# A change to a kernel

A Trainium2 kernel in Tile. Each change is traced through the code before it is run; then its result is given, and at the end why.

## The inputs

From the reference program:

~~~python
kernel_name = 'mk_cond_resid_d4_seqx_r4_20ee24'
~~~

The reference program's inputs, by name, type and shape:

~~~text
x: float32 [4, 512, 512]
cond_2048: float32 [4, 512]
L0_cond_W_emb: float32 [512, 1024]
L0_cond_b_emb: float32 [1024]
L0_cond_g_norm: float32 [512]
L0_cond_W_qkv: float32 [512, 1536]
L0_cond_g_q: float32 [32]
L0_cond_g_k: float32 [32]
L0_cond_W_out: float32 [512, 512]
L1_cond_W_ih: float32 [512, 1536]
L1_cond_W_hh: float32 [512, 1536]
L1_cond_b_ih: float32 [1536]
L1_cond_b_hh: float32 [1536]
L3_cond_b: float32 [512]
~~~

## The kernel

This version passes the check below. Parts that the changes do not touch are left out, as marked.

~~~python
from contextlib import ExitStack
import concourse.bass as bass
import concourse.tile as tile
from concourse import mybir
from concourse.masks import make_identity
F16 = mybir.dt.float16
F32 = mybir.dt.float32
I32 = mybir.dt.int32
AF = mybir.ActivationFunctionType
ALU = mybir.AluOpType
AX = mybir.AxisListType
ENG = mybir.EngineType
B, T, D, H = 4, 512, 512, 16
P = 128
NB = T // 32
# ... lines 16 to 19 left out
PE_SLOT = 1150
SLOT0, NS0 = 1300, 64
OFF2 = 120
WARM = 384
GI_T = 2
PR0 = {k: (-180, 2) for k in ("LK", "S", "TP", "AV")}
PR0["RL"] = (-140, 0)
PR = dict(LX=(86, 0), XH=(-226, 0), Q=(-27, 0), R=(-389, 0), ON=(-294, 0),
          TO=(-110, 0), WO=(-65, 0), GI=(-82, 0), C1=(489, 0),
# ... lines 29 to 35 stand in the diff
        self.name, self.deps, self.chunks, self.stages = name, list(deps), list(chunks), list(stages)
        self.acq, self.rel, self.settle = list(acq), list(rel), settle
        self.after = list(after)
        self.prio = prio
        self.ci = 0
        self.si = 0
        self.started = False
        self.pe_step = None
        self.next_stage = None
        self.done = None
        self.stage_lag = stage_lag or [1] * len(self.stages)
class Queue:
    def __init__(self, caps):
        self.free = dict(caps)
        self.pending = []
        self.step = 0
    def add(self, tasks):
        self.pending = sorted(self.pending + list(tasks), key=lambda t: t.prio)
    def _ready(self, t):
        return (all(d.done is not None and d.done <= self.step for d in t.deps)
                and all(d.started for d in t.after))
    def _start(self, t):
# ... lines 58 to 62 left out
        for tag in t.acq:
            need[tag] = need.get(tag, 0) + 1
        if any(self.free[tag] < n for tag, n in need.items()):
            return False
        for tag in t.acq:
# ... lines 68 to 70 left out
    def _finish_chunks(self, t):
        t.pe_step = self.step
        t.next_stage = self.step + (t.stage_lag[0] if t.stages else 0)
        if not t.stages:
            self._complete(t)
    def _complete(self, t):
        t.done = self.step + t.settle
        for tag in t.rel:
            self.free[tag] += 1
    def head(self, budget):
        left = dict(budget)
        for t in self.pending:
            if t.done is not None:
                continue
            if not t.chunks and not t.started and self._start(t):
                t.pe_step = self.step
                t.next_stage = self.step
                if not t.stages:
                    self._complete(t)
                    continue
            if t.started and t.ci >= len(t.chunks) and t.si < len(t.stages) and t.next_stage <= self.step:
                ops = t.stages[t.si]
                cost = {}
                for e, c, _ in ops:
                    cost[e] = cost.get(e, 0) + c
                if all(left.get(e, 1e9) >= c or left.get(e) == budget.get(e) for e, c in cost.items()):
# ... lines 97 to 101 left out
                    if t.si == len(t.stages):
# ... lines 103 to 106 left out
    def pe(self, budget):
        left = budget
        self.cols = 0
        for t in self.pending:
            if t.done is not None or t.ci >= len(t.chunks):
# ... lines 112 to 114 left out
            while t.ci < len(t.chunks) and t.chunks[t.ci][0] <= left:
                c, fn = t.chunks[t.ci]
                fn()
                left -= c
                self.cols += COLS.get(c, 512)
                t.ci += 1
            if t.ci == len(t.chunks):
# ... lines 122 to 124 left out
    def flush(self, until, budget=1e9, fill=None, hook={}):
        n = 0
        while not all(t.done is not None and t.done <= self.step for t in until):
            self.head({})
            used = self.pe(budget)
            if fill:
                fill(used)
            self.step += 1
            n += 1
            if n in hook:
                hook[n]()
            assert n < 10000, [t.name for t in until if t.done is None]
def body(ctx, tc, x, cond, W_emb, b_emb, g_norm, W_qkv, g_q, g_k, W_out, W_ih, W_hh, b_ih, b_hh, L3_b, out):
    nc = tc.nc
    PS = bass.MemoryType.PSUM
    cst = ctx.enter_context(tc.tile_pool(name="cst", bufs=1))
# ... lines 141 to 147 left out
    def pm(name):
        return pb.tile([P, 512], F32, name=name, tag="m", bufs=2)
    ident = cst.tile([P, P], F32, name="ident")
    make_identity(nc, ident)
    wsI = cst.tile([P, P], F32, name="wsI")
    nc.vector.tensor_scalar(wsI, ident, WS, 1.0, ALU.mult, ALU.mult)
    bones = cst.tile([P, 32], F32, name="bones")
    nc.vector.memset(bones, 0.0)
    nc.vector.tensor_reduce(bones[:, 0:4], ident.rearrange("p (q s) -> p q s", q=4), AX.X, ALU.add)
    brow = cst.tile([P, 1], F32, name="brow")
    nc.vector.tensor_reduce(brow, ident.rearrange("p (q s) -> p q s", q=4)[:, :, 4:8], AX.XY, ALU.add)
    rows = cst.tile([34, P], F32, name="rows")
    VT = cst.tile([P, 34], F32, name="VT")
    gnT, beT, l3T = VT[:, 0:4], VT[:, 4:12], VT[:, 12:16]
    condT = VT[:, 16:32].rearrange("p (b j) -> p j b", j=4)
    gkk = cst.tile([P, 1], F32, name="gkk")
    def load_rows():
        nc.sync.dma_start(rows[16:32, :], cond.rearrange("b (j p) -> (b j) p", p=P))
        nc.sync.dma_start(rows[0:4, :], g_norm.rearrange("(j p) -> j p", p=P))
        nc.sync.dma_start(rows[4:12, :], b_emb.rearrange("(j p) -> j p", p=P))
        nc.sync.dma_start(rows[12:16, :], L3_b.rearrange("(j p) -> j p", p=P))
        for n, g in ((32, g_q), (33, g_k)):
            nc.sync.dma_start(rows[n:n + 1, :].rearrange("o (q s) -> o q s", q=4),
                              g.unsqueeze(0).unsqueeze(0).to_broadcast([1, 4, 32]))
        pvt = pm("pvt")
        nc.tensor.transpose(pvt[:, 0:34], rows, ident[0:34, 0:34])
# ... lines 174 to 178 left out
    RS = cst.tile([P, NB], F32, name="RS")
    Whi = cst.tile([P, 4, 3, D], F16, name="Whi")
    Wlo = cst.tile([P, 4, 3, D], F16, name="Wlo")
    V = cst.tile([P, 16, D], F32, name="V")
    bias = cst.tile([P, 3, D], F32, name="bias")
    bhn = cst.tile([P, P], F32, name="bhn")
    zz = cst.tile([P, 512], F16, name="zz")
    ZT = [cst.tile([P, 2, 16, 4], F32, name=f"ZT{i}") for i in range(2)]
    D0 = [cst.tile([P, 16, 2], F32, name=f"D0{i}") for i in range(2)]
    BT = [cst.tile([P, 4, 8, 4], F16, name=f"BT{i}") for i in range(2)]
# ... lines 189 to 197 left out
    def keep_warm(n, to=None):
# ... lines 199 to 202 left out
    KD = drm.tile([2, 4, P, B, T], F16, name="KD")
    XD = [drm.tile([P, 2, 4, B, P], F16, name=f"XD{k}") for k in range(4)]
    WD = {n: drm.tile([P, 2, 4, D], F16, name=f"WD{n}") for n in ("o", "q", "r", "z", "n")}
    GD = [drm.tile([4, B, 32, 3, P], F32, name=f"GD{i}") for i in range(NB)]
# ... lines 207 to 233 left out
    EARLY = ("rt", "QS", "qh", "ql", "sq", "rv", "rq", "mx", "nb", "ls", "rqs", "nrq")
    ear = ctx.enter_context(tc.tile_pool(name="ear", bufs=1))
    def at(name, shape, dt=F32, bufs=1, tag=None):
        return (ear if name in EARLY else att).tile(shape, dt, name=name, tag=tag or name, bufs=bufs)
    def x_rows(i):
        return x[:, 32 * i:32 * i + 32, :]
    def load_x(i):
        xb = at("xb", [P, D], bufs=3)
        nc.sync.dma_start(xb, x_rows(i))
        return xb
    def transpose4(dst, src, js=range(4)):
        for j in js:
            nc.tensor.transpose(dst[:, 128 * j:128 * j + 128], src[:, 128 * j:128 * j + 128], ident)
    def ab(t):
        return t.rearrange("p j b -> p (j b)").unsqueeze(2).to_broadcast([P, 16, 32])
    def lt(name, shape, dt=F32, bufs=1, tag=None):
        return lat.tile(shape, dt, name=name, tag=tag or name, bufs=bufs)
    KSC, WSC = {}, {}
    def load_ks(c):
        ks = ksp.tile([96, 2, B, T], F16, name="KS", tag="KS", bufs=3)
        for part, src in ((0, 0), (1, 1), (2, 0)):
            nc.sync.dma_start(ks[32 * part:32 * part + 32],
                              KD[src, c // 2, 64 * (c % 2):64 * (c % 2) + 64].rearrange("(q d) b t -> d q b t", q=2))
        return ks
    WR = {}
    def load_w(n):
        WR[n] = lt(f"WR{n}", [P, 2, 4, D], F16)
# ... lines 261 to 267 stand in the diff
        s = {}
        def add(name, h=0, **k):
            pr = (PR0, PR1)[i] if i < 2 else PR
            p, dp = pr[name[:2] if name[:2] in pr else name[0]]
            t = Task(name, prio=100 * i + p + dp * h + (OFF2 if i == 2 and p < 0 else 0), **k)
            tl.append(t)
            return t
        def ldx():
            s["xb"] = load_x(i)
        def ldxh():
            XN_[i // 4] = at("xhl", [P, 2, 4, B, P], F16)
            nc.sync.dma_start(XN_[i // 4], XD[i // 4])
        if not first:
            LX = add(f"LX{i}", acq=[] if pre_q else ["xb"], stages=[[("DMA", 0, ldx)]], settle=3)
        if i == 2 or (i > 2 and i % 4 == 0):
            XT_[i // 4] = add(f"XH{i}", deps=[XT_[i // 4 - 1]] if i > 2 else [], acq=["xhl"], stages=[[("DMA", 0, ldxh)]], settle=4)
        def turn(dst, src, tag="m"):
            def piece(j):
                def f():
                    if j == 0:
                        s[dst] = pb.tile([P, 512], F32, name="pt_", tag=tag, bufs=2)
                    transpose4(s[dst], s[src], (j,))
# ... lines 290 to 292 left out
        def qch(j, part):
            def f():
                if j == 0 and part == 0:
                    s["pq"] = pm("pq")
                for n in range(2 * part, 2 * part + 2):
                        a, wi, k = MMS[n]
                        xa = s[("xh", "xl")[a]] if pre_q else XN_[i // 4][:, a]
                        xa = xa[:, k, :, 32 * (i % 4):32 * (i % 4) + 32]
                        o = s["pq"][:, 128 * j:128 * j + 128].rearrange("p (b t) -> p b t", b=4)
                        nc.tensor.matmul(o, (s["wq"] if pre_q else WR["q"])[:, wi, k, 128 * j:128 * j + 128], xa, start=(n == 0), stop=(n == 11))
            return f
        def qs0():
            s["qh"] = at("qh", [P, 4, P], F16)
            s["sq"] = at("sq", [P, 4, P])
            f4 = s["pq"].rearrange("p (j t) -> p j t", j=4)
            nc.scalar.activation(s["qh"], f4, AF.Copy, scale=IWS)
            nc.scalar.activation(s["sq"], f4, AF.Square, scale=IWS)
        def qs1():
            s["ql"] = at("ql", [P, 4, P], F16)
# ... lines 312 to 318 stand in the diff
                part, q = n // 4, n % 4
                src = ("qh", "qh", "ql")[part]
                nc.sync.dma_start(s["QS"][32 * part:32 * part + 32, :, q, :], s[src][32 * q:32 * q + 32])
        if not pre_q:
            Q = add(f"Q{i}", deps=[XT_[i // 4]] + last["R"], acq=["m", "q", "QS"], chunks=[(111, qch(j, u)) for j in range(4) for u in range(6)],
                    stages=[[("ACT", 960, qs0)], [("DVE", 600, qs1), ("DMA", 0, qs2)]], rel=["m"] + (["xhl"] if i % 4 == 3 else []))
        def rch():
            s["pr"] = pm("pr")
# ... lines 327 to 329 left out
        def rs0():
            v = at("rv", [P, 16])
            rt = at("rt", [P, 4, 32])
            nc.vector.transpose(rt.rearrange("p j r -> p (j r)"), s["pr"][:, 0:128])
            nc.vector.tensor_scalar(v.rearrange("p (j q) -> p j q", j=4), rt[:, :, 0:4], 1.0 / 32, EPS, ALU.mult, ALU.add)
            rq = at("rq", [P, 16])
            s["mx"] = at("mx", [P, 16], bufs=3)
            s["nb"] = at("nb", [P, 16], bufs=3)
            s["ls"] = at("ls", [P, 16], bufs=3)
# ... lines 339 to 342 left out
        def rs1():
            rq = s["rs"][0]
            s["rqs"] = at("rqs", [P, 16], bufs=3)
            nc.gpsimd.tensor_scalar(s["rqs"], rq, 1.0 / KS_SCALE, 1.0, ALU.mult, ALU.mult)
            s["nrq"] = at("nrq", [P, 16], bufs=3)
            nc.gpsimd.tensor_scalar(s["nrq"], rq, -1.0 / KS_SCALE, 1.0, ALU.mult, ALU.mult)
        if pre_q:
            R = Task(f"R{i}")
            R.started, R.done = True, 0
            for tag in ("xb", "QS", "L"):
                q_.free[tag] -= 1
        else:
            R = add(f"R{i}", deps=[Q], acq=["m", "L"], chunks=[(330, rch)], stages=[[("DVE", 410, rs0), ("Pool", 4800, lambda: None)]], rel=["m", "q"], settle=2)
        last["R"] = [R]
        s["ks"], s["PX"], s["PT"] = {}, {}, {}
        def ldk(j):
            def f():
                s["ks"][j] = load_ks(j)
# ... lines 361 to 366 left out
        def sch(j, q, u):
            def f():
                if u == 0:
                    s[("s", j, q)] = pb.tile([P, 512], F32, name="ps", tag="s", bufs=2)
                t = s[("s", j, q)]
                for b in (2 * u, 2 * u + 1):
                    nc.tensor.matmul(t[32 * b:32 * b + 32, :], s["QS"][:, j, q, 32 * b:32 * b + 32],
                                     s["ks"][2 * j + q // 2][:, q % 2, b, :], start=True, stop=True, skip_group_check=True)
            return f
        def smax(j, q):
            def f():
                h = 4 * j + q
                nc.vector.tensor_reduce(s["mx"][:, h:h + 1], s[("s", j, q)], AX.X, ALU.max)
                (nc.vector if first else nc.gpsimd).tensor_tensor(s["nb"][:, h:h + 1], s["mx"][:, h:h + 1], s["nrq"][:, h:h + 1], ALU.mult)
            return f
        def sexp(j, q):
            def f():
                h = 4 * j + q
                pe_ = at("PX", [P, D], bufs=4)
                s["PX"][h] = pe_
                nc.scalar.activation(pe_, s[("s", j, q)], AF.Exp, bias=s["nb"][:, h:h + 1], scale=s["rqs"][:, h:h + 1],
                                     accum_out=s["ls"][:, h:h + 1])
# ... lines 389 to 391 left out
                def f():
                    if j == 0:
                        s[("pt", h)] = pb.tile([P, 512], F32, name="ptp", tag="s" if ps else "m", bufs=2)
                    transpose4(s[("pt", h)], s["PX"][h], (j,))
                return f
            return [(109, piece(j)) for j in range(4)]
        def tps(h):
            def f():
                s["PT"][h] = at("PT", [P, 4, P], bufs=4)
                pt_ = s["PT"][h].rearrange("p k t -> p (k t)")
                if first and h % 2:
                    nc.vector.tensor_copy(pt_, s[("pt", h)])
                else:
                    nc.scalar.activation(pt_, s[("pt", h)], AF.Copy)
            return f
        def avch(h, kt):
            def f():
                if h == 0 and kt == 0:
                    s["po"] = pb.tile([P, 512], F32, name="po", tag="O", bufs=1)
                for b in range(B):
                    nc.tensor.matmul(s["po"][32 * b:32 * b + 32, 32 * h:32 * h + 32],
                                     s["PT"][h][:, kt, 32 * b:32 * b + 32], V[:, 4 * b + kt, 32 * h:32 * h + 32],
                                     start=(kt == 0), stop=(kt == 3), skip_group_check=True)
            return f
        for j in range(4):
            for q in range(4):
                h = 4 * j + q
                if q % 2 == 0:
                    lks[h // 2] = lk = add(f"LK{i}.{h}", h, acq=["KS"], stages=[[("DMA", 0, ldk(h // 2))]], settle=3)
                STask[h] = add(f"S{i}.{h}", h, deps=[R, lk], acq=["s", "P"], after=last["S"], chunks=[(138, sch(j, q, u)) for u in range(2)],
                               stages=[[("DVE", 600, smax(j, q)), ("Pool", 150, lambda: None)], [("ACT", 720, sexp(j, q))]],
                               rel=["s"] + (["KS"] if q % 2 == 1 else []), settle=int(first))
                last["S"] = [STask[h]]
                TPs[h] = add(f"TP{i}.{h}", h, deps=[STask[h]], after=last["TP"], acq=["m", "PT"], chunks=tpch(h),
                             stages=[[("ACT", 490, tps(h))]], rel=["m", "P"], settle=int(first))
                last["TP"] = [TPs[h]]
                dep = [TPs[h]] + ([prev_av] if prev_av else [])
                AVs[h] = add(f"AV{i}.{h}", h, deps=dep, chunks=[(137, avch(h, kt)) for kt in range(4)],
                             acq=["O"] if h == 0 else [], rel=["PT"])
                prev_av = AVs[h]
        def recip():
            s["rl"] = at("rl", [P, 16])
            nc.vector.reciprocal(s["rl"], s["ls"])
        def on():
            recip()
            rl = s["rl"]
            s["o"] = at("o", [P, D])
            nc.vector.tensor_tensor(s["o"].rearrange("p (h d) -> p h d", h=16), s["po"].rearrange("p (h d) -> p h d", h=16),
                                    rl.unsqueeze(2).to_broadcast([P, 16, 32]), ALU.mult)
        def tos():
            s["oh"] = at("oh", [P, 4, P], F16, tag="x1h")
            s["ol"] = at("ol", [P, 4, P], F16, tag="x1l")
            of = s["oh"].rearrange("p j t -> p (j t)")
            nc.scalar.activation(of, s["pto"], AF.Copy)
            nc.vector.tensor_tensor(s["ol"].rearrange("p j t -> p (j t)"), s["pto"], of, ALU.subtract)
        def resid(dst, j, start):
            J = slice(128 * j, 128 * j + 128)
            nc.tensor.matmul(dst[:, J], s["xb"][:, J], wsI, start=start, stop=False)
            nc.tensor.matmul(dst[:, J], s["o"][:, J], wsI, start=False, stop=False)
        def woch(j, part):
            def f():
                if j == 0 and part < 0:
                    s["pw"] = pm("pw")
                if part < 0:
                    resid(s["pw"], j, True)
                for n in range(max(2 * part, 0), 2 * part + 2):
                        a, wi, k = MMS[n]
                        xa = ("oh", "ol")[a]
                        nc.tensor.matmul(s["pw"][:, 128 * j:128 * j + 128], WR["o"][:, wi, k, 128 * j:128 * j + 128],
                                         s[xa][:, k, :], start=False, stop=(n == 11))
            return f
        def wos():
            X1[i] = lt("x1", [P, D], bufs=3)
            s["x1h"] = at("x1h", [P, 4, P], F16)
            nc.scalar.activation(s["x1h"].rearrange("p j t -> p (j t)"), s["pw"], AF.Copy, scale=IWS)
            nc.scalar.activation(X1[i], s["pw"], AF.Copy, scale=IWS)
        def wos1():
            s["x1l"] = at("x1l", [P, 4, P], F16)
            nc.vector.scalar_tensor_tensor(s["x1l"].rearrange("p j t -> p (j t)"), s["pw"], IWS,
                                           s["x1h"].rearrange("p j t -> p (j t)"), ALU.mult, ALU.subtract)
        def chain():
            ON = add(f"ON{i}", deps=[AVs[15]], acq=["o"], stages=[[("DVE", 800, on)]], stage_lag=[1], rel=["O", "QS", "L"])
            TO = add(f"TO{i}", deps=[ON], acq=["m"], chunks=turn("pto", "o"), stages=[[("ACT", 480, tos), ("DVE", 600, lambda: None)]], rel=["m"], settle=1)
            WO = add(f"WO{i}", deps=[TO, LX], acq=["m", "x1"], chunks=[(230 if u < 0 else 111, woch(j, u)) for j in range(4) for u in range(-1, 6)],
                     stages=[[("ACT", 960, wos)], [("DVE", 600, wos1)]], rel=["m", "xb", "o"], settle=1)
            gis = []
            for g, n in enumerate("rzn"):
                def gch(g, n, part):
                    def f():
                        if part == 0:
                            s["pgi" + n] = pm("pgi")
                        c = slice(256 * (part // 12), 256 * (part // 12) + 256)
                        a, wi, k = MMS[part % 12]
                        nc.tensor.matmul(s["pgi" + n][:, c], s[("x1h", "x1l")[a]][:, k, :], WR[n][:, wi, k, c],
                                         start=(part % 12 == 0), stop=(part % 12 == 11))
                    return f
                def gst(g, n):
                    def f():
                        gs = at("gs", [P, 4, P])
                        pj = "p (j q s) -> p q j s"
                        nc.vector.tensor_tensor(gs.rearrange("p q (j s) -> p q j s", j=4), s["pgi" + n].rearrange(pj, j=4, q=4),
                                                bias[:, g].rearrange(pj, j=4, q=4), ALU.add)
                        nc.sync.dma_start(GD[i][:, :, :, g, :].rearrange("q b t c -> (b t) q c"), gs)
                    return f
                gis.append(add(f"GI{i}{n}", deps=[WO], acq=["m", "gi"], chunks=[(108, gch(g, n, p)) for p in range(24)],
                               stages=[[("DVE", 600, gst(g, n))]], rel=["m", "gi"], settle=1))
        if first:
            add("RL0", deps=[STask[15]], stages=[[("DVE", 170, recip)]])
        else:
            chain()
        if not pre_q:
            return tl
        def qall(w, XHL):
            def f():
                s["wq"], (s["xh"], s["xl"]) = w, XHL[0]
                for j in range(4):
                    for u in range(6):
                        qch(j, u)()
            return f
# ... lines 511 to 517 stand in the diff
            for n in "orzn":
                load_w(n)
            nx["ldk"](2)()
            load_w("q")
            nx["lk"][2].started, nx["lk"][2].done = True, q_.step
            q_.free["KS"] -= 1
            rl = s["rl"]
            o = s["o"] = at("o", [P, D])
            pto, pw = pm("pto"), pm("pw")
            ohl = at("ohl", [P, 2, 4, P], F16, tag="xhl")
            oh, ol = ohl[:, 0], ohl[:, 1]
            for j in range(4):
                nc.vector.tensor_tensor(o[:, J[j]].rearrange("p (h d) -> p h d", h=4),
                                        s["po"][:, J[j]].rearrange("p (h d) -> p h d", h=4),
                                        rl[:, 4 * j:4 * j + 4].unsqueeze(2).to_broadcast([P, 4, 32]), ALU.mult)
            for j in range(4):
                nc.tensor.transpose(pto[:, J[j]], o[:, J[j]], ident)
            p4 = pto.rearrange("p (j t) -> p j t", j=4)
            nc.scalar.activation(oh, p4, AF.Copy)
# ... lines 537 to 541 left out
            q_.add(ahead)
            q_.flush(ahead)
            X1[i] = lt("x1", [P, D], bufs=3)
            xh, xl = at("x1h", [P, 4, P], F16), at("x1l", [P, 4, P], F16)
            def wo(j):
                resid(pw, j, True)
                for n, (a, wi, k) in enumerate(MMS[:4] + MMS[8:] + MMS[4:8]):
                    nc.tensor.matmul(pw[:, J[j]], WR["o"][:, wi, k, J[j]], (oh, ol)[a][:, k, :], start=False, stop=(n == 11))
            def x1(j):
                nc.scalar.activation(xh[:, j], pw[:, J[j]], AF.Copy, scale=IWS)
                nc.vector.scalar_tensor_tensor(xl[:, j], pw[:, J[j]], IWS, xh[:, j], ALU.mult, ALU.subtract)
                nc.scalar.activation(X1[i][:, J[j]], pw[:, J[j]], AF.Copy, scale=IWS)
            pg = {}
            def gik(k):
                for n in "rzn":
                    if k == 0:
                        pg[n] = pm("pgn") if n == "n" else pb.tile([P, 512], F32, name="pgi" + n, tag="s", bufs=2)
# ... lines 559 to 564 left out
            x1(0)
            av(0)
            wo(1)
            x1(1)
# ... lines 569 to 572 left out
            x1(2)
            wo(3)
            gik(1)
            x1(3)
# ... lines 577 to 580 left out
            for g, n in enumerate("rzn"):
                gs[n] = at("gs" + n, [P, 4, P], tag=("gs", "PT", "o")[g], bufs=(1, 4, 1)[g])
# ... lines 583 to 585 left out
            for tag in ("QS", "L", "xb"):
                q_.free[tag] += 1
            q_.free["x1"] -= 1
            q_.free["P"] += 3
            for n in range(3):
                for t in nx["heads"][n]:
                    t.started, t.done, t.ci = True, q_.step, len(t.chunks)
            return gs
        return dict(tasks=tl, q=qall, qs=qst, qd=qd, r=rch, rs=rs0, rsn=lambda: rsqrt_ops(*s["rs"], 16, ear, nc.vector),
# ... lines 595 to 597 left out
    with ExitStack() as pre_ctx:
        pre = pre_ctx.enter_context(tc.tile_pool(name="pre", bufs=1))
        pre_ctx.enter_context(tc.manual_schedule(engines={ENG.PE, ENG.DVE, ENG.Activation, ENG.Pool, ENG.SP}))
        def pt(name, shape, dt=F32, bufs=1, tag=None):
            return pre.tile(shape, dt, name=name, tag=tag or name, bufs=bufs)
        def stage(src):
            w = pt("wst", [P, 2, D], bufs=5)
# ... lines 605 to 611 left out
        def load_xp(i):
            XS[i] = pt("xp", [P, D], bufs=8)
# ... lines 614 to 621 left out
        def scale_shift():
            pss = pb.tile([P, 512], F32, name="pss", tag="O", bufs=1)
            nc.tensor.matmul(pss[:, 0:256], zz[:, 0:128], zz[:, 0:256], start=True, stop=True, skip_group_check=True)
            for k in range(4):
                for u in range(4):
                    nc.tensor.matmul(pss[32 * u:32 * u + 4, 0:256], condT[:, k, :],
                                     WE[k][:, u // 2, 256 * (u % 2):256 * (u % 2) + 256],
                                     start=False, stop=(k == 3), skip_group_check=True)
            sr = pt("junk", [P, D])[:, 0:256]
            nc.vector.tensor_copy(sr, pss[:, 0:256])
            pst = pb.tile([P, 512], F32, name="pst", tag="O", bufs=1)
            for v in range(2):
                nc.tensor.transpose(pst[:, 128 * v:128 * v + 128], sr[:, 128 * v:128 * v + 128], ident)
            ss = pt("ss", [P, 8, 4])
            nc.vector.tensor_tensor(ss.rearrange("p (u v) b -> p u v b", u=4),
                                    pst[:, 0:256].rearrange("p (v u r) -> p u v r", v=2, u=4)[:, :, :, 0:4],
                                    beT.rearrange("p (u v) -> p u v", u=4).unsqueeze(3).to_broadcast([P, 4, 2, 4]), ALU.add)
            nc.vector.scalar_tensor_tensor(AC, ss[:, 0:4, :], 1.0, gnT.unsqueeze(2).to_broadcast([P, 4, 4]),
# ... lines 640 to 642 left out
        def x_sq(kt, c):
            if c == 0:
                sq_[kt] = pt("ssq", [P, 4], bufs=2)
            junk = pt("junk", [P, D])
# ... lines 647 to 653 left out
        def x_newton(kt):
            v = pt("ssv", [P, 4], bufs=2)
            nc.vector.tensor_scalar(v, sq_[kt], 1.0 / D, EPS, ALU.mult, ALU.add)
            gens.append(rsqrt_ops(RS[:, 4 * kt:4 * kt + 4], v, 4, pre, nc.vector))
        YS, PY, XN, XHL = {}, {}, {}, {}
        def x_y(i):
            YS[i] = XS[i]
            nc.scalar.activation(YS[i], XS[i], AF.Copy, scale=RS[:, i:i + 1])
        def x_t(i, tag=None):
            PY[i] = pb.tile([P, 512], F32, name="py", tag=tag, bufs=2 if tag == "s" else 1) if tag else pm("py")
            transpose4(PY[i], YS[i])
        def x_n(i, e):
            kt = i // 4
            if i % 4 == 0:
                XHL[kt] = (pt("XH", [P, 4, B, P], F16, bufs=2), pt("XL", [P, 4, B, P], F16, bufs=2))
            XN[i] = pt("xnp", [P, D], bufs=4)
# ... lines 670 to 676 left out
        def x_hl(i, e):
            kt, c = i // 4, i % 4
            xm4 = XN[i].rearrange("p (j b t) -> p j b t", j=4, b=4)
            XH, XL = XHL[kt]
            nc.scalar.activation(XH[:, :, :, 32 * c:32 * c + 32], xm4, AF.Copy)
# ... lines 682 to 691 left out
        WKV = pt("WKV", [P, 2, 4, 2, D], F16)
        for i in range(4, 8):
            load_xp(i)
        def kv_split(k):
            nc.scalar.activation(WKV[:, 0, k], W4[k], AF.Copy, scale=WS)
# ... lines 697 to 715 left out
            def f(w):
                if n == "q":
                    o = wq[:, :, 2 * m:2 * m + 2]
                else:
                    o = pt("wsp", [P, 2, 2, D], F16, bufs=2)
                nc.scalar.activation(o[:, 0], w, AF.Copy, scale=WS)
                nc.vector.scalar_tensor_tensor(o[:, 1], w, WS, o[:, 0], ALU.mult, ALU.subtract)
                if n == "q":
                    return [(WD[n][:, :, 2 * m + k, :], o[:, :, k]) for k in range(2)]
                return [(WD[n][:, :, 2 * m:2 * m + 2, :], o)]
            return rows_2k(src, c0, m), f
        def ih(gates, k, scale):
            def f(w):
                o = pt("wsp", [P, 2, 2, D], F16, bufs=2)
                nc.scalar.activation(o[:, 0], w, AF.Copy, scale=scale)
                nc.vector.scalar_tensor_tensor(o[:, 1], w, scale, o[:, 0], ALU.mult, ALU.subtract)
                if len(gates) == 2:
                    return [(WD[g][:, :, k, :], o[:, :, u, :]) for u, g in enumerate(gates)]
                return [(WD[gates][:, :, 2 * k:2 * k + 2, :], o)]
            return (rows_k(W_ih, 0, k) if len(gates) == 2 else rows_2k(W_ih, 1024, k)), f
        def hh(g, k):
            def f(w):
                ks = slice(k, k + 1) if g == 0 else slice(2 * k, 2 * k + 2)
                gs = slice(0, 2) if g == 0 else slice(2, 3)
                hi, lo = (v[:, ks, gs].rearrange("p k g c -> p (k g) c") for v in (Whi, Wlo))
                nc.scalar.activation(hi, w, AF.Copy, scale=WS)
                nc.vector.scalar_tensor_tensor(lo, w, WS, hi, ALU.mult, ALU.subtract)
                return []
            return (rows_k(W_hh, 0, k) if g == 0 else rows_2k(W_hh, 1024, k)), f
        def gate_bias(g):
            def f(w):
                nc.scalar.activation(bias[:, g], w[:, 0], AF.Copy, scale=WS if g < 2 else 2 * WS)
                nc.vector.scalar_tensor_tensor(bias[:, g], w[:, 1], WS, bias[:, g], ALU.mult, ALU.add)
                if g == 2:
                    for qq in range(4):
                        r = slice(32 * qq, 32 * qq + 32)
                        nc.gpsimd.tensor_scalar(bhn[r, :].rearrange("p (j s) -> p j s", j=4),
                                                w[r, 1].rearrange("p (j q s) -> p q j s", j=4, q=4)[:, qq],
                                                brow[r], WS, ALU.mult, ALU.mult)
                return []
# ... lines 756 to 759 left out
        wq = V[:, 3:16:4, :].bitcast(F16).rearrange("p k (w c) -> p w k c", w=2)
        def later_load(n):
# ... lines 762 to 764 left out
            w = pt("wst", [P, 2, D], bufs=5)
            for u, srcv in enumerate((b_ih, b_hh)):
                nc.sync.dma_start(w[:, u], srcv[512 * src:512 * src + 512].unsqueeze(0).to_broadcast([P, 512]))
# ... lines 768 to 771 left out
        def proj(v, kt, b):
            p = pb.tile([P, 512], F32, name="pkv", tag="s", bufs=2)
            XH, XL = XHL[kt]
# ... lines 775 to 780 left out
        def k_evac(p, kt, b):
            def f():
                if b == 0:
                    KV4[kt] = pt("kv4", [P, 4, 16], bufs=2)
                kr = pt("Kr", [P, D], bufs=7)
                KV4[kt, b] = kr
                nc.scalar.activation(kr, p, AF.Copy, scale=IWS)
                sk = pt("sk", [P, D])
                nc.gpsimd.tensor_tensor(sk, kr, kr, ALU.mult)
                KV4[kt, b, "s"] = sk
            return f
        def k_red(kt, b):
            def f():
                nc.vector.tensor_reduce(KV4[kt][:, b], KV4[kt, b, "s"].rearrange("p (h d) -> p h d", h=16), AX.X, ALU.add)
            return f
        def k_newton(kt):
            def f():
                kw = pt("kw", [P, 64], bufs=1)
                nc.vector.tensor_scalar(kw, KV4[kt].rearrange("p b h -> p (b h)"), 1.0 / 32, EPS, ALU.mult, ALU.add)
                rk = pt("rk", [P, 64], bufs=2)
                gens.append(rsqrt_ops(rk, kw, 64, pre, nc.vector))
                KV4[kt, "r"] = rk
            return f
        def k_norm(kt, b):
            def f():
                kn = pt("kn", [P, D], bufs=2)
                KV4[kt, b, "n"] = kn
                nc.vector.tensor_tensor(kn.rearrange("p (h d) -> p h d", h=16),
                                        KV4[kt, b].rearrange("p (h d) -> p h d", h=16),
                                        KV4[kt, "r"][:, 16 * b:16 * b + 16].unsqueeze(2).to_broadcast([P, 16, 32]), ALU.mult)
            return f
        def k_t(kt, b):
            def f():
                KV4[kt, b, "t"] = pm("pkt")
                transpose4(KV4[kt, b, "t"], KV4[kt, b, "n"])
            return f
        def k_out(kt, b):
            def f():
                K12 = pt("K12", [P, 2, 4, P], F16, bufs=3)
                p3 = KV4[kt, b, "t"].rearrange("p (j t) -> p j t", j=4)
                nc.scalar.activation(K12[:, 0], p3, AF.Copy, scale=gkk)
                nc.vector.scalar_tensor_tensor(K12[:, 1], p3, gkk, K12[:, 0], ALU.mult, ALU.subtract)
                KV4[kt, b, "o"] = K12
            return f
        def k_store(kt, b):
            def f():
                for part in range(2):
                    nc.sync.dma_start(KD[part, :, :, b, 128 * kt:128 * kt + 128].rearrange("j p t -> p j t"),
                                      KV4[kt, b, "o"][:, part])
            return f
        def v_evac(p, kt, b):
            def f():
                nc.scalar.activation(V[:, 4 * b + kt, :], p, AF.Copy, scale=IWS)
# ... lines 834 to 839 left out
        for kt in range(4):
            g0 = KPOS[kt]
            if kt > 0:
# ... lines 843 to 849 left out
                for c in range(4):
                    on(vec, h0 + 1 + c, lambda i=i0 + c: x_y(i))
                    on(tr, h0 + 2 + c, lambda i=i0 + c: x_t(i, "O"))
# ... lines 853 to 898 left out
                fn()
            if g < 32:
                v, kt, b = ORDER[g]
                ev = (v_evac if v else k_evac)(p, kt, b)
    ksp = ctx.enter_context(tc.tile_pool(name="ksp", bufs=1, reuse_waits="tile"))
    att = ctx.enter_context(tc.tile_pool(name="att", bufs=1, reuse_waits="tile"))
    lat = ctx.enter_context(tc.tile_pool(name="lat", bufs=1, reuse_waits="tile"))
    def scan_constants():
# ... lines 907 to 922 stand in the diff
        need[1] = [t for t in need[1] if t not in ahead + late]
        q_.add(need[0] + ahead)
        q_.flush(need[0] + ahead, 1300, lambda used: keep_warm(max(0, int((800 - used) / 160))), {8: scan_constants})
        gs0 = bts[0]["tail"](bts[1], late)
    for i in range(1, NB):
        if i > 1:
            need[i] = block_tasks(i)
        q_.add(need[i])
    wk = ctx.enter_context(tc.tile_pool(name="wk", bufs=3))
# ... lines 932 to 937 left out
    def dup(v):
        return v.rearrange("p (k b) -> p k b", k=4).unsqueeze(2).to_broadcast([P, 4, 2, 4])
    def seed_first(t, y):
# ... lines 941 to 945 left out
        for qq in range(4 * y):
            r = 32 * qq
            nc.tensor.matmul(Y[r:r + 32, :], ident[:, r:r + 32], bhn, start=True, stop=True, skip_group_check=True)
# ... lines 949 to 952 left out
    def seedX(t):
        nc.scalar.activation(X.rearrange("p (g c) -> p g c", g=2), G[(t // 4) % 2][:, t % 4, 0:2, :], AF.Copy)
    def seedY(t):
        nc.scalar.activation(Y, G[(t // 4) % 2][:, t % 4, 2, :], AF.Copy)
    def prep(A, HS, t):
        Bt = BT[t % 2]
        HH = wk.tile([P, 16], F32, name="HH", tag="HH")
        nc.vector.tensor_tensor(Bt[:, :, 0:4:2, :], dup(HS[:, :, 1]), dup(A[:, :, 1]), ALU.subtract)
# ... lines 961 to 1013 stand in the diff
    nc.vector.tensor_copy(HS[:, :, 1].rearrange("p (j b) -> p j b", j=4), condT)
    A = wk.tile([P, 16, 2], F16, name="A", tag="A")
    nc.vector.tensor_copy(A, HS)
    with tc.manual_schedule(engines={ENG.PE, ENG.DVE, ENG.Activation, ENG.Pool, ENG.SP}):
        seed_first(0, 0)
        Bt, HH = prep(A, HS, 0)
        due = None
# ... lines 1021 to 1030 stand in the diff
                q_.flush(need[due // 8])
                load_g(due)
                due = None
            elif due and due % 8:
                load_g(due)
                due = None
            q_.head(dict(DVE=DVE_B, ACT=ACT_B, Pool=POOL_B))
            def mm(dst, lhs, M, W, k, cols):
                for qq in range(4):
                    nc.tensor.matmul(dst[32 * qq:32 * qq + M, :], lhs, W[:, k, cols].rearrange("p g (j q s) -> p q g j s", j=4, q=4)[:, qq], start=False, stop=True,
                                     skip_group_check=True)
            for k in range(4):
                mm(X, A[:, 4 * k:4 * k + 4, 1], 4, Wlo, k, slice(0, 2))
            for k in range(4):
                mm(X, Bt[:, k, 0:2, :].rearrange("p s b -> p (s b)"), 8, Whi, k, slice(0, 2))
            if t == 0:
                seed_first(0, 1)
            for k in range(4):
                mm(Y, Bt[:, k, 4:8].rearrange("p s b -> p (s b)"), 16, Wlo, k, slice(2, 3))
            for k in range(4):
                mm(Y, Bt[:, k, 0:4].rearrange("p s b -> p (s b)"), 16, Whi, k, slice(2, 3))
            TX = wk.tile([P, 8, 32], F32, name="TX", tag="TX", bufs=1)
            nc.vector.transpose(TX.rearrange("p a r -> p (a r)"), X)
            S = wk.tile([P, 64], F32, name="S", tag="S", bufs=1)[:, 0:32]
            nc.vector.tensor_tensor(S.rearrange("p (a b) -> p a b", a=8), TX[:, :, 0:4], TX[:, :, 4:8], ALU.add)
# ... lines 1056 to 1058 left out
            nc.scalar.activation(d0[:, :, 1], zt[:, 1, :, 2], AF.Copy, scale=-0.5, bias=0.5)
            D1 = wk.tile([P, 16, 2], F32, name="D1", tag="D1")
            An = wk.tile([P, 16, 2], F16, name="A", tag="A")
            HSn = wk.tile([P, 16, 2], F32, name="HS", tag="HS")
# ... lines 1063 to 1067 left out
            if 1 < t + 1 < T:
                seedY(t + 1)
            if t == 0:
                seed_first(1, 0)
                seed_first(1, 1)
            q_.pe(SLOT0 if t < NS0 else PE_SLOT)
            keep_warm(-(-(WARM - q_.cols) // 384), pm("warm")[:, 0:384] if q_.free["m"] else None)
            nc.vector.tensor_tensor_scan(f(An), f(d0), f(D1), 0.0, ALU.mult, ALU.add)
            nc.vector.tensor_tensor_scan(f(HSn), f(d0), f(D1), 0.0, ALU.mult, ALU.add)
# ... lines 1077 to 1084 stand in the diff
        q_.flush(ct)
_INS = ["x", "cond_2048", "L0_cond_W_emb", "L0_cond_b_emb", "L0_cond_g_norm", "L0_cond_W_qkv", "L0_cond_g_q",
        "L0_cond_g_k", "L0_cond_W_out", "L1_cond_W_ih", "L1_cond_W_hh", "L1_cond_b_ih", "L1_cond_b_hh", "L3_cond_b"]
def kernel(**inputs):
    import numpy as np
    import concourse.bacc as bacc
    from concourse.bass_utils import run_bass_kernel_spmd
    arrays = {n: np.ascontiguousarray(np.asarray(inputs[n])) for n in _INS}
    nc = bacc.Bacc("TRN2", target_bir_lowering=False, num_devices=1, dynamic_dma_scratch_size=256)
    args = [nc.dram_tensor(f"in_{n}_dram", a.shape, mybir.dt.from_np(a.dtype), kind="ExternalInput").ap()
            for n, a in arrays.items()]
    args.append(nc.dram_tensor("out_0_dram", (B, T, D), F32, kind="ExternalOutput").ap())
# ... lines 1097 to 1103 left out
~~~

## The check

Each version is built for the chip and then run in the instruction-level simulator with its race detector on. The run must end, and the outputs must be finite and agree with the reference within bounds. A version can fail by a data race, a semaphore race, a deadlock, NaN or inf, wrong values, a read of memory that it has not written, or a refusal by the build. The simulator fills memory that was never written with NaN and refuses most reads of bytes that still belong to an earlier tile. Tile gives a tile its slot at its first write; tiles of one tag take their slots in the order in which the code first writes them, while other ready work may be reordered; a deadlock over slots is found when the kernel is built.

## Change 1, to the kernel above

~~~diff
--- before.py
+++ after.py
@@ -29,7 +29,7 @@
           TX=(245, 0), LK=(159, 1.1), S=(4, 4.8), TP=(52, 4.7), AV=(115, 2.6))
 PR1 = dict(PR, ON=(305, 0), TO=(-313, 0), WO=(-28, 0), GI=(-131, 0),
            LK=(128, 0.3), S=(67, 5.1), TP=(100, 6.1), AV=(-432, 6.6))
-COLS = {230: 256, 138: 192, 137: 64, 109: 128, 330: 128, 111: 256, 108: 256}
+COLS = {218: 256, 219: 256, 230: 256, 138: 192, 137: 64, 109: 128, 330: 128, 111: 256, 108: 256}
 DVE_B, ACT_B, POOL_B = 1130, 1900, 3300
 class Task:
     def __init__(self, name, deps=(), chunks=(), stages=(), acq=(), rel=(), settle=0, stage_lag=None, after=(), prio=0):
@@ -261,7 +261,7 @@
         nc.sync.dma_start(WR[n], WD[n])
     X1, XN_, XT_ = {}, {}, {}
     last = dict(S=[], TP=[], R=[])
-    q_ = Queue(dict(m=2, s=2, O=1, P=4, PT=4, xb=3, xhl=1, QS=3, q=1, KS=3, o=1, gi=1, x1=3, L=3))
+    q_ = Queue(dict(m=2, s=2, O=1, P=4, PT=4, xb=3, xhl=1, QS=2, q=1, KS=3, o=1, gi=1, x1=3, L=3))
     def block_tasks(i):
         first, pre_q = i == 0, i < 2
         tl = []
@@ -312,7 +312,7 @@
             f4 = s["pq"].rearrange("p (j t) -> p j t", j=4)
             nc.vector.scalar_tensor_tensor(s["ql"], f4, IWS, s["qh"], ALU.mult, ALU.subtract)
         def qs2():
-            s["QS"] = at("QS", [96, 4, 4, P], F16, bufs=3)
+            s["QS"] = at("QS", [96, 4, 4, P], F16, bufs=2)
             qd(0, 12)
         def qd(n0, n1):
             for n in range(n0, n1):
@@ -511,7 +511,7 @@
         def qst():
             qs0()
             qs1()
-            s["QS"] = at("QS", [96, 4, 4, P], F16, bufs=3)
+            s["QS"] = at("QS", [96, 4, 4, P], F16, bufs=2)
         def tail(nx, ahead):
             J = [slice(128 * j, 128 * j + 128) for j in range(4)]
             s["xb"] = load_x(i)
@@ -907,16 +907,18 @@
         for g in G:
             nc.gpsimd.memset(g, 0.0)
             nc.gpsimd.tensor_scalar(g[:, :, 2, :], bhn.unsqueeze(1).to_broadcast([P, 4, P]), 1.0, 1.0, ALU.mult, ALU.mult)
-        for tl_ in (x2b[1], x3b[1]):
-            nc.gpsimd.memset(tl_, 0.0)
+        for tl_ in (x2b[0], x3b):
+            nc.gpsimd.memset(tl_[:, :, 0:3, :], 0.0)
         for v, m in ((sel, 1), (selY, 2)):
             nc.gpsimd.memset(v, 0.0)
             nc.gpsimd.tensor_scalar(v[:, :, 4 * m:4 * m + 4], ident.rearrange("p (b t) -> p t b", b=4)[:, 0:2, :], 1.0, 1.0,
                                     ALU.mult, ALU.mult)
     sel, selY = lt("sel", [P, 2, 8]), lt("selY", [P, 2, 12])
     G = [lt(f"G{i}", [P, 4, 3, P]) for i in range(2)]
-    x2b = [lt(f"x2b{i}", [P, 16, 35]) for i in range(2)]
-    x3b = [lt(f"x3b{i}", [P, 16, 35]) for i in range(2)]
+    x2b = [lt(f"x2b{i}", [P, 4, 35, 4]) for i in range(2)]
+    x3b = lt("x3b", [P, 4, 35, 4])
+    DG = lt("DG", [P, 4, 4, P])
+    w31 = lt("w31", [P, 4])
     with tc.manual_schedule(engines={ENG.PE, ENG.DVE, ENG.Activation, ENG.Pool, ENG.SP}):
         ahead = [t for t in need[1] if t.name in ("LK1.0", "S1.0", "S1.1", "LK1.2", "S1.2")]
         late = [t for t in need[1] if t.name == "S1.3"]
@@ -961,53 +963,50 @@
         nc.scalar.activation(Bt[:, :, 1:8:2, :], A[:, :, 1].rearrange("p (k b) -> p k b", k=4).unsqueeze(2).to_broadcast([P, 4, 4, 4]), AF.Copy)
         nc.scalar.activation(HH, HS[:, :, 1], AF.Copy, scale=0.5)
         return Bt, HH
-    HSB = {}
+    def diag(j, k):
+        def f():
+            if j == 0 and k == 0:
+                nc.gpsimd.tensor_scalar(w31, condT[:, :, 3], 1.0, 1.0, ALU.mult, ALU.add)
+            nc.gpsimd.tensor_scalar(DG[:, j, k, :], ident, condT[:, j, k:k + 1] if k < 3 else w31[:, j:j + 1], 1.0, ALU.mult, ALU.mult)
+        return f
+    DGT = Task("DG", prio=0, stages=[[("Pool", 400, diag(j, k))] for j in range(4) for k in range(4)], settle=1)
     def conv_tasks(i):
         s = {}
-        a, pa = x2b[i % 2], x2b[(i + 1) % 2]
-        c, pc = x3b[i % 2], x3b[(i + 1) % 2]
-        def f0():
-            e = nc.gpsimd
-            e.tensor_scalar(a[:, :, 0:3], pa[:, :, 32:35], 1.0, 1.0, ALU.mult, ALU.mult)
-            e.tensor_scalar(c[:, :, 0:3], pc[:, :, 32:35], 1.0, 1.0, ALU.mult, ALU.mult)
-            e.tensor_tensor(a[:, :, 3:35], X1[i].rearrange("p (a t) -> p a t", t=32),
-                            HSB[i].rearrange("p (a t) -> p a t", t=32), ALU.add)
-        def taps(which, jp, ks):
-            def g():
-                for k in ks:
-                    for j in (2 * jp, 2 * jp + 1):
-                        J = slice(4 * j, 4 * j + 4)
-                        if which == 0:
-                            nc.vector.scalar_tensor_tensor(c[:, J, 3:35], a[:, J, k:k + 32], condT[:, j, k:k + 1],
-                                                           a[:, J, 3:35] if k == 0 else c[:, J, 3:35], ALU.mult, ALU.add)
-                        else:
-                            x4 = s["x4"].rearrange("p (a t) -> p a t", t=32)
-                            nc.vector.scalar_tensor_tensor(x4[:, J, :], c[:, J, k:k + 32], condT[:, j, k:k + 1],
-                                                           x4[:, J, :], ALU.mult, ALU.add)
-            return g
-        def f1():
-            s["x4"] = lt("x4", [P, D])
-            x4 = s["x4"].rearrange("p (a t) -> p a t", t=32)
-            for j in range(4):
-                J = slice(4 * j, 4 * j + 4)
-                nc.gpsimd.tensor_scalar(x4[:, J, :], c[:, J, 3:35], 1.0, l3T[:, j:j + 1], ALU.mult, ALU.add)
-        def conv(w):
-            return [[("DVE", 526, taps(w, jp, (k,)))] for jp in range(2) for k in range(4)]
-        C1 = Task(f"C1{i}", prio=100 * i + PR["C1"][0], stages=[[("Pool", 1600, f0)]] + conv(0) + [[("Pool", 1100, f1)]] + conv(1),
-                  acq=["cv"], rel=["x1"])
-        def toc(j):
-            def f():
-                if j == 0:
+        a, c = x2b[i % 2], x3b
+        def first_(j, kk):
+            def f():
+                if j == 0 and kk == 0:
+                    s["pc"] = pm("pc")
+                for k in (kk, kk + 1):
+                    nc.tensor.matmul(s["pc"][:, 128 * j:128 * j + 128], DG[:, j, k, :], a[:, j, k:k + 32, :].rearrange("p t b -> p (t b)"),
+                                     start=(k == 0), stop=(k == 3))
+            return f
+        def evac():
+            nc.gpsimd.tensor_scalar(c[:, :, 0:3, :], c[:, :, 32:35, :], 1.0, 1.0, ALU.mult, ALU.mult)
+            nc.scalar.activation(c[:, :, 3:35, :].rearrange("p j t b -> p j (t b)"), s["pc"].rearrange("p (j n) -> p j n", j=4), AF.Copy)
+        def second(j, kk):
+            def f():
+                if j == 0 and kk == 0:
                     s["px4"] = pm("px4")
-                transpose4(s["px4"], s["x4"], (j,))
+                o = s["px4"][:, 128 * j:128 * j + 128]
+                if kk == 0:
+                    nc.tensor.matmul(o, ident[0:34, 12 + j:13 + j].to_broadcast([34, P]), rows, start=True, stop=False)
+                for k in (kk, kk + 1):
+                    nc.tensor.matmul(o, c[:, j, k:k + 32, :].rearrange("p t b -> p (t b)"), DG[:, j, k, :], start=False, stop=(k == 3))
             return f
         def tos():
-            ob = lt("ob", [P, D], tag="x4")
+            ob = lt("ob", [P, D])
             nc.scalar.activation(ob, s["px4"], AF.Copy)
-            nc.sync.dma_start(out[:, 32 * i:32 * i + 32, :], ob)
-        TX = Task(f"TX{i}", prio=100 * i + PR["TX"][0], deps=[C1], acq=["m"], chunks=[(109, toc(j)) for j in range(4)], stages=[[("ACT", 480, tos)]], rel=["m", "cv"])
-        return [C1, TX]
+            nc.sync.dma_start(out[:, 32 * i:32 * i + 32, :].rearrange("b t d -> t b d"), ob)
+        parts = [(j, kk) for j in range(4) for kk in (0, 2)]
+        C1 = Task(f"C1{i}", prio=100 * i + PR["C1"][0], deps=[DGT], acq=["m", "cv"], chunks=[(218, first_(*u)) for u in parts],
+                  stages=[[("ACT", 480, evac)]], rel=["m", "x1"], settle=1)
+        C2 = Task(f"TX{i}", prio=100 * i + PR["TX"][0], deps=[C1], acq=["m"], chunks=[(219, second(*u)) for u in parts],
+                  stages=[[("ACT", 480, tos)]], rel=["m", "cv"])
+        return [C1, C2]
     q_.free["cv"] = 1
+    q_.add([DGT])
+    CT = {}
     load_g(0)
     HS = wk.tile([P, 16, 2], F32, name="HS", tag="HS")
     nc.vector.memset(HS, 0.0)
@@ -1021,10 +1020,10 @@
         for t in range(T):
             i = t // 32
             zt, d0 = ZT[t % 2], D0[t % 2]
-            if t % 32 == 0:
-                HSB[i] = lt("hsb", [P, D], bufs=2)
-                if i > 0:
-                    q_.add(conv_tasks(i - 1))
+            if t % 32 == 0 and i > 0:
+                q_.flush(CT.get(i - 2, []))
+                CT[i - 1] = conv_tasks(i - 1)
+                q_.add(CT[i - 1])
             if t % 4 == 0 and t + 4 < T:
                 due = t // 4 + 1
             if due and due % 8 == 0 and (t % 4 == GI_T or all(u.done is not None and u.done <= q_.step for u in need[due // 8])):
@@ -1077,8 +1076,10 @@
             A, HS = An, HSn
             if t + 1 < T:
                 Bt, HH = prep(A, HS, t + 1)
-            nc.gpsimd.tensor_scalar(HSB[i].rearrange("p (a t) -> p a t", t=32)[:, :, t % 32], HS[:, :, 1], 1.0, 1.0,
-                                    ALU.mult, ALU.mult)
+            nc.gpsimd.tensor_tensor(x2b[i % 2][:, :, 3 + t % 32, :], X1[i].rearrange("p (j b t) -> p j b t", j=4, b=4)[:, :, :, t % 32],
+                                    HS[:, :, 1].rearrange("p (j b) -> p j b", j=4), ALU.add)
+            if t % 32 == 31 and i + 1 < NB:
+                nc.gpsimd.tensor_scalar(x2b[(i + 1) % 2][:, :, 0:3, :], x2b[i % 2][:, :, 32:35, :], 1.0, 1.0, ALU.mult, ALU.mult)
             q_.step += 1
         ct = conv_tasks(NB - 1)
         q_.add(ct)
~~~

### Trace

1. The diff, in order.
- `COLS` gains 218 and 219, which affects only the `cols` count.
- The `QS` capacity goes from 3 to 2 in `q_`, and `bufs` for tag `QS` goes from 3 to 2 in `qs2` and `qst`.
- `scan_constants` zeroes `tl_[:, :, 0:3, :]` of `x2b[0]` and `x3b`. The old code zeroed all of `x2b[1]` and `x3b[1]`.
- `x2b` becomes two `[P, 4, 35, 4]` tiles and `x3b` becomes one. `DG` `[P, 4, 4, P]` and `w31` are new.
- `HSB`, `f0`, `taps` and `f1` go. `diag`/`DGT`, `first_`, `evac` and `second` come, with PSUM tag `m` for `pc` and `px4`.
- `CT` and a flush of `CT.get(i - 2, [])` are added at block starts.
- At each step Pool writes column `3 + t % 32` of `x2b[i % 2]`, and at `t % 32 == 31` it copies three columns into the other tile.

2. QS: can two slots jam the queue? Blocks 0 and 1 each run `q_.free[tag] -= 1` for `QS`, so 2 becomes 0. `tail` of block 0 gives one back, so Q2 can start. ON1 has `rel=["O", "QS", "L"]` and hangs on `AVs[15]` of block 1, which needs nothing from Q3. Q3 then takes that slot. `_start` tests all tags before it takes any, so no partial hold arises. When Q3 writes the slot, every S matmul of block 1 has been issued, because ON1 is behind them. This closes.

3. Space. Removed: 4096 B (one `QS` slot), 4096 (`hsb`), 2240 (one `x3b`). Added: 8192 (`DG`) and 16 (`w31`). `ob` replaces the 2048 B that the `x4` tag held. The net is down by about 2.2 KB, so there is no pressure from here.

4. Diagonal matrices. `w31` is `condT[:, :, 3]` times 1 plus 1, which folds the residual `a[:, 3:35]` into tap 3. `DG[:, j, k]` is `ident` scaled per partition. Pool touches only SBUF here. `C1` has `deps=[DGT]`, and DGT's sixteen stages write every `(j, k)`; `j == 0, k == 0` writes `w31` before its first use at `k == 3`. This is sound.

5. First convolution. The output at `j` is `DG.T @ a`, so partition p is scaled by its own tap and the columns are `(t, b)`. For k = 0..3, columns `k:k+32` cover 0..34 of 35. `start=(k == 0)` clears the bank's bits for each j, but group j-1 has finished by then: parts run `(j,0), (j,2)` in order. By the Trainium skill's PSUM page, cleared bits leave the data alone, so earlier columns survive.

6. Second convolution. With `c` as the stationary operand and `DG` as the moving one, the output is rows `(t, b)` by 128 features. The bias matmul uses column `12 + j` of `ident[0:34]` broadcast, and that picks row `12 + j` of `rows`, which is where `L3_b` is loaded. All 34 rows are written by `load_rows`. `out[...].rearrange("b t d -> t b d")` matches rows ordered `(t, b)`. The meaning is right.

7. Who writes `x2b` columns 0:3 and 3:35? For i = 0 the memset gives `x2b[0]` columns 0:3, and steps t = 0..31 write 3..34. At t = 31 the columns 32:35, written at t = 29, 30, 31, are copied to `x2b[1]` columns 0:3. For a middle block, i = 7, the same copy goes from `x2b[1]` to `x2b[0]`. At t = 511 the guard `i + 1 < NB` stops it. Every byte has a writer.

8. Who writes `x3b` before its first read? The only initial write is in `scan_constants`: `nc.gpsimd.memset(tl_[:, :, 0:3, :], 0.0)`, so columns 0, 1, 2 are zero and columns 3..34 are untouched. The first `conv_tasks(0)` is made at t = 32. Its `evac` begins, with no test on `i`, with `nc.gpsimd.tensor_scalar(c[:, :, 0:3, :], c[:, :, 32:35, :], ...)`. It reads columns 32, 33, 34 of `x3b`. The next line, `nc.scalar.activation(c[:, :, 3:35, :]...)`, is what first writes those columns, and it comes after in program order. Does anything else write them? `x3b` appears only in `lt("x3b", ...)`, the memset and `c`. `second` only reads `c`.

9. Follow the read. At block 0 the zeros in columns 0:3 are replaced by unwritten bytes. The `lat` pool is opened after `pre` is closed, so those bytes may also have belonged to a `pre` tile; their exact address is not printed. Either way they are bytes this tile has not written: NaN fill or another tile's data. The old code was safe because `pc` for i = 0 was `x3b[1]`, zeroed in full, columns 32:35 included. If the read were let through, `second(j, 0)` with k = 0 would multiply columns 0..2 by `DG`, and a NaN would spread across the rows of t = 0, 1, 2 and, since a matmul sums over partitions with zeros off the diagonal, over every feature.

10. Could a reordering save it? The tasks run under `manual_schedule` for all five engines, and the copy precedes the evacuation in the text. A tracked write-after-read even makes ScalarE wait for Pool. No schedule places the write first.

11. Reuse of `x3b` across blocks: `cv` has one unit, taken by `C1` and released by the task named `TX`, so block i's `evac` follows the reads of block i-1. For i ≥ 1 columns 32:35 hold the previous block's tail, which is right.

12. Reuse of `x2b`: the flush at t = 32i drains `CT[i - 2]` before block i writes columns 3 up. The carry at t = 32i - 1 into `x2b[i % 2]` columns 0:3 precedes that flush. If `C1` of block i-2, added at t = 32(i - 1), were still pending then, its halo would be overwritten and values would be wrong. Whether it is pending depends on queue budgets that cannot be totalled here. It stays a possible second fault, and no earlier than block 2.

13. `X1[i]` is read at step t in block i, and `WO` writes it ahead of `GI`, which `load_g` waits for through the flush of `need`. Its slot goes back with `C1`, after the block's last read. No fault there.

14. Ranking. Step 8 is certain on every schedule and is met at the first `evac`, before the possible halo fault of step 12. The forecast is a failure by a read of `x3b` columns 32:35 that nothing has written. NaN in the output would be its consequence.

Verdict before the run: it reads memory that it has not written, or goes out of bounds (chance of passing: 3 in 100).

### Result

The version read memory that it had not written, or went out of bounds.

~~~text
RuntimeError: Attempt to read data for sbuf tensor x3b_1755 (id: 332) accessed memory that's potentially conflicting with
  - kv4_1299 (line 602, 
~~~

## Trying a fix

Steps 8 and 9 found it: the first `evac` reads columns 32:35 of `x3b_1755`, bytes that still belong to `kv4_1299` of the `pre` pool; the message is cut there. The memset must cover all of `x3b`. Step 12's carry also moves, behind the flush.

~~~diff
--- before.py
+++ after.py
@@ -909,5 +909,5 @@
             nc.gpsimd.tensor_scalar(g[:, :, 2, :], bhn.unsqueeze(1).to_broadcast([P, 4, P]), 1.0, 1.0, ALU.mult, ALU.mult)
         for tl_ in (x2b[0], x3b):
-            nc.gpsimd.memset(tl_[:, :, 0:3, :], 0.0)
+            nc.gpsimd.memset(tl_, 0.0)
         for v, m in ((sel, 1), (selY, 2)):
             nc.gpsimd.memset(v, 0.0)
@@ -1023,4 +1023,5 @@
             if t % 32 == 0 and i > 0:
                 q_.flush(CT.get(i - 2, []))
+                nc.gpsimd.tensor_scalar(x2b[i % 2][:, :, 0:3, :], x2b[(i - 1) % 2][:, :, 32:35, :], 1.0, 1.0, ALU.mult, ALU.mult)
                 CT[i - 1] = conv_tasks(i - 1)
                 q_.add(CT[i - 1])
@@ -1079,6 +1080,4 @@
             nc.gpsimd.tensor_tensor(x2b[i % 2][:, :, 3 + t % 32, :], X1[i].rearrange("p (j b t) -> p j b t", j=4, b=4)[:, :, :, t % 32],
                                     HS[:, :, 1].rearrange("p (j b) -> p j b", j=4), ALU.add)
-            if t % 32 == 31 and i + 1 < NB:
-                nc.gpsimd.tensor_scalar(x2b[(i + 1) % 2][:, :, 0:3, :], x2b[i % 2][:, :, 32:35, :], 1.0, 1.0, ALU.mult, ALU.mult)
             q_.step += 1
         ct = conv_tasks(NB - 1)
~~~

The full memset gives the first `evac` zeros in columns 32:35, so its copy leaves a zero halo. The carry now runs once per block start, after `CT[i - 2]` has read the old halo and before `conv_tasks(i - 1)` exists; columns 32:35 of the previous block are complete by then. No tile grows. The remaining risk is a value or ordering fault in the new convolution that the first read hid; it seems small. Chance of passing: 86 in 100.

The patched version passed the check.

The passing run confirms the cure of the read; the patched version was not run on a chip. That the memset "must cover all of `x3b`" is too strong: zeros in columns 32:35 alone suffice, because `evac` then writes columns 0:3 before `second` reads them; or, with columns 0:3 zeroed, `evac` could skip its copy at block 0. The moved carry, placed behind the flush, orders it after the old halo's reads, but its need is unproven.

## Why change 1 failed

The deciding rule is the check's: it refuses most reads of bytes that still belong to an earlier tile, and it refused this one. Before the change, the copy for block 0 took its columns from `x3b[1]`, which was zeroed whole.

By the code, a chip would be harmed (not run): the stale bytes replace the zeros, and `second` feeds columns 0 to 2 into output steps 0, 1 and 2 of block 0.

The trace in hindsight. The forecast of the trace was right, and step 8 decided it. Step 9 left open NaN fill or a `pre` tile's data; the message shows a `pre` tile's data under at least some of the bytes read, since `kv4` comes from `pt("kv4", ...)`.

The patched version moves the carry behind the flush, so its pass does not settle step 12's doubt. Its "no earlier than block 2" is false: the first carry at risk is at t = 63, the last step of block 1, and it could overwrite the halo that `C1` of block 0 reads. So step 14's order, with the first `evac` ahead of that fault, is not certain either; the unwritten read does not depend on it. Step 14's NaN in the output does not follow from the read alone: stale data of `kv4` would be numbers, which spoil values without NaN, and the message is cut before it could name what else lies under the columns read.

Step 13 rests on the printed `q_.flush(need[due // 8])`, which runs before `load_g(due)`; the body of `load_g`, which is left out, is not needed for it.

To carry over. When a change moves the source of a carry or shrinks its initial memset, trace the first block: check that the columns the carry reads have a writer before that first copy, or that the copy is skipped there.
